# A change to a kernel

A Trainium2 kernel in raw Bass. Each change is traced through the code before it is run; then its result is given, and at the end why.

## The inputs

From the reference program:

~~~python
kernel_name = 'mk_gnn_resnorm_d4_gnn_r8_0bbd6f'
~~~

The reference program's inputs, by name, type and shape:

~~~text
x: float32 [12500, 128]
src: int32 [200000]
dst: int32 [200000]
L0_gnn_W1_l: float32 [128, 128]
L0_gnn_b1: float32 [128]
L0_gnn_W1_r: float32 [128, 128]
L0_gnn_W2_l: float32 [128, 128]
L0_gnn_b2: float32 [128]
L0_gnn_W2_r: float32 [128, 128]
L1_gnn_eps: float32 [1]
L1_gnn_W1: float32 [128, 128]
L1_gnn_b1: float32 [128]
L1_gnn_g1: float32 [128]
L1_gnn_beta1: float32 [128]
L1_gnn_W2: float32 [128, 128]
L1_gnn_b2: float32 [128]
L1_gnn_g2: float32 [128]
L1_gnn_beta2: float32 [128]
L2_gnn_W: float32 [128, 256]
L2_gnn_b: float32 [128]
L3_gnn_W: float32 [128, 128]
L3_gnn_a: float32 [1, 256]
~~~

## The kernel

This version passes the check below. Parts that the changes do not touch are left out, as marked.

~~~python
import concourse.bass as bass
from concourse import mybir
from contextlib import ExitStack
P = 128
D = 128
N_NODES = 12500
N_EDGES = 200000
J = 8
CHUNK = P * J
CHUNKS = -(-N_EDGES // CHUNK)
EDGES = CHUNKS * CHUNK
COLS = CHUNKS * J
BLOCKS = -(-N_NODES // P)
NODES = BLOCKS * P
PAD_NODE = NODES - 1
STEPS = 3 * BLOCKS + 1
EMPTY = STEPS - (CHUNKS + BLOCKS - 1)
ACC_BLOCKS = BLOCKS + EMPTY
TURNS = CHUNKS - 1
RING = 4
LAPS = CHUNKS // RING
ROW = D + 2
G = 2
GROUPS = BLOCKS // G
W = G * P
LOT = 7
LOTS = BLOCKS // LOT
DST_SHIFT = 14
BLOCK_SHIFT = 7
BIG = 3.0e38
LN_EPS = 1e-5
BN_EPS = 1e-5
LRELU_SLOPE = 0.2
SAGE1, SAGE2, GIN, EDGE, GAT = range(5)
WALKS_BEFORE = {SAGE1: 0, SAGE2: 1, GIN: 2, GAT: 3}
SCATTER_AFTER = {SAGE1: 3, SAGE2: 13, GIN: 30, EDGE: 3}
PLAIN_TURNS = 2
COUNT_TURNS = -(-BLOCKS // 4)
# ... lines 39 to 44 stand in the diff
assert NODES <= 1 << DST_SHIFT and 1 << BLOCK_SHIFT == P
class Tally:
    def __init__(self, engine, sem):
        self.engine, self.sem, self.n, self.offset = engine, sem, 0, 0
    def up(self, instruction):
        self.n += 1
        instruction.then_inc(self.sem, 1)
    def done(self):
        self.engine.wait_ge(self.sem, self.offset + self.n)
    def link(self, instruction):
        self.up(instruction)
        self.done()
    def enter(self, i, per):
        self.at, self.per, self.offset = self.n, per, i * per
    def leave(self, times):
        assert self.n - self.at == self.per, (self.n - self.at, self.per)
        self.n = self.at + self.per * times
        self.offset = 0
def gnn(nc, A, out):
    fp32, bf16, i32 = mybir.dt.float32, mybir.dt.bfloat16, mybir.dt.int32
    ALU, ACT = mybir.AluOpType, mybir.ActivationFunctionType
    ds = bass.ds
    with ExitStack() as ctx:
        def sb(name, shape, dt=fp32):
            return ctx.enter_context(nc.sbuf_tensor(name, shape, dt))
        def sem(name):
            return ctx.enter_context(nc.semaphore(name))
        def dram(name, shape, dt=fp32):
# ... lines 73 to 82 left out
        col_dram = dram("col_dram", (EDGES,), i32)
        p_dram = dram("p_dram", (NODES,))
        acc = sb("acc", [P, ACC_BLOCKS, D + 1])
        X = sb("X", [P, BLOCKS, D])
        Y = sb("Y", [P, ACC_BLOCKS * D])
        key = sb("key", [P, COLS], mybir.dt.int16)
        ring = sb("ring", [P, RING * J, ROW])
        onehot = sb("onehot", [P, 3, J, P])
        work = sb("work", [P, 2, J * P])
# ... lines 92 to 112 left out
        chunk_at = sb("chunk_at", [1, 2, STEPS], i32)
        steps_to = sb("steps_to", [1, 2, CHUNKS], i32)
        count = sb("count", [P, 4 * COUNT_TURNS])
        offs = sb("offs", [P, BLOCKS])
        inv = sb("inv", [P, BLOCKS])
        deg = sb("deg", [P, BLOCKS])
        lone = sb("lone", [P, BLOCKS])
        last_i = sb("last_i", [P, BLOCKS], i32)
        pick_idx = sb("pick_idx", [P, 2, LOT], i32)
        mv = sb("mv", [P, BLOCKS, 2])
        rstd = sb("rstd", [P, BLOCKS])
        lmv = sb("lmv", [P, LOT, 2])
        lstat = sb("lstat", [P, LOT, 6])
        bn = sb("bn", [P, 2, 4])
        ps = ctx.enter_context(nc.psum_tensor("ps", [P, 8, 512], fp32))
        Yn = Y[:, 0:NODES].rearrange("p (b f) -> p b f", f=D)
        acc_flat = acc[:, :, :].rearrange("p b f -> p (b f)")
        acc_z = acc[:, 0:BLOCKS, 0:D]
        acc_wh = acc_flat[:, 0:BLOCKS * ROW].rearrange("p (b r) -> p b r", r=ROW)
        iota_i = acc_flat[:, 0:STEPS].bitcast(i32)
# ... lines 133 to 140 stand in the diff
        fed_b = work4[:, :, 0:2 * G, :]
        turned_b = work4[:, :, 2 * G:4 * G, :]
        rowsT = hot[:, 0:2, :]
        products = work[:, 0, :].rearrange("p (j n) -> p j n", n=P)
        score = work[:, 1, 0:3 * J].rearrange("p (a j) -> p a j", j=J)
        maxT = work[:, :, :]
        starts_b = hot[:, 2, :].bitcast(bf16).rearrange("p (a n) -> p a n", a=2)
        lot_a = hot[:, 0, 0:LOT * D].rearrange("p (b f) -> p b f", f=D)
        lot_ps = ps[:, 0:2, :].rearrange("p a n -> p (a n)")[:, 0:LOT * D].rearrange("p (b f) -> p b f", f=D)
        lot_b = hot[:, 1, 0:LOT * D].rearrange("p (b f) -> p b f", f=D)
        lot_c = hot[:, 2, 0:LOT * D].rearrange("p (b f) -> p b f", f=D)
        stats = hot[:, 2, 0:GROUPS * 6].rearrange("p (g t) -> p g t", t=6)
        before = work[:, 0, 0:STEPS].bitcast(bf16).rearrange("p (a k) -> p a k", a=2)
        SORT = NODES - 4 * COLS
        spare, place, place_i, _ = (Y[:, SORT + i * COLS:SORT + (i + 1) * COLS] for i in range(4))
        h_lot = (lot_a, lot_c)
        e_lot = (lot_b, work[:, 0, 0:LOT * D].rearrange("p (b f) -> p b f", f=D))
        bucket, mine = spare.bitcast(bf16)[:, 0:COLS], spare.bitcast(bf16)[:, COLS:2 * COLS]
        is_start = Y[:, SORT + 3 * COLS:SORT + 4 * COLS]
        raw_dst, raw_prev, raw_src, raw_key = (Y[:, i * COLS:(i + 1) * COLS].bitcast(i32) for i in range(4))
        rank = ps[:, 3:7, :].rearrange("p a n -> p (a n)")[:, 0:COLS]
        OWN_BANK, TURN_BANK, MIX_BANK, SIDE_BANK = 0, 3, 5, 7
        def by_chunk(v):
            return v.rearrange("(c p j) -> p c j", p=P, j=J)
        def as_chunks(v):
            return v.rearrange("p (c j) -> p c j", j=J)
        S = {n: sem(n) for n in """
            samples_loaded keys_loaded src_loaded marks_loaded consts_loaded iotas ready_consts counted
# ... lines 169 to 177 stand in the diff
            for n in ("idx_here", "gathered", "scattered", "place_here", "row_stored"))
        picked = [sem(f"picked{a}") for a in range(2)]
        starts_here = [sem(f"starts_here{a}") for a in range(2)]
        fed, turned, copied, mixed, used, stored = (
            {n: sem(f"{w}_{n}") for n in ("sage1", "sage2", "gin1", "gin2", "gin3", "edge", "gat")}
            for w in ("fed", "turned", "copied", "mixed", "used", "stored"))
        idx_src = {q: by_chunk(A["src"]) for q in (SAGE1, SAGE2, GIN, EDGE)}
        idx_src[GAT] = by_chunk(col_dram)
        table = {SAGE1: A["x"], SAGE2: h1_rows, GIN: x1_rows, EDGE: z_rows, GAT: wh_rows}
# ... lines 187 to 192 stand in the diff
                for half in (1, 0):
                    body(2 * i + 2 - half, half)
            if last:
                last(GROUPS - 1, 0)
        def staged(engine, make, use, chain=None, per=0):
            make(0, 0)
            make(1, 1)
            make(2, 0)
            use(0, 0)
            with engine.Fori(0, (GROUPS - 3) // 2) as i:
                if chain:
                    chain.enter(i, 2 * per)
# ... lines 205 to 207 left out
                if chain:
                    chain.leave((GROUPS - 3) // 2)
            use(GROUPS - 2, 1)
            use(GROUPS - 1, 0)
        block = ctx.enter_context(nc.Block())
        @block.sync
        def _(sp):
            def load(dst, src, s):
                sp.dma_start(dst, src).then_inc(S[s], 16)
# ... lines 217 to 223 left out
            def announce(q, r, lap):
                sp.wait_ge(gathered[r], 16 * J * (q * LAPS + lap + 1))
                sp.sem_inc(S["chunks_here"], 1)
# ... lines 227 to 236 left out
            def feed_scatter(q):
# ... lines 238 to 240 left out
                with sp.Fori(lap0, lap0 + n - 1) as lap:
                    for r in range(RING):
                        sp.wait_ge(scattered[r], 16 * J * (lap + 1))
                        settle(sp)
                        stage_place(r, (lap + 1) * RING + r)
                for r in range(RING):
                    sp.wait_ge(scattered[r], 16 * J * (lap0 + n))
# ... lines 248 to 254 left out
            for i in range(RING):
                at = slice(i * LAPS, (i + 1) * LAPS)
# ... lines 257 to 269 left out
            sp.wait_ge(S["pair_out"], 16)
            sp.wait_ge(S["starts_out"], 16)
            sp.wait_ge(S["place_out"], 16)
            feed_scatter(SAGE1)
            first_idx(SAGE2)
            sp.wait_ge(stored["sage1"], 16 * GROUPS)
# ... lines 276 to 286 left out
            def store_max(r, c):
                sp.dma_start(max_rows.rearrange("(c p j) f -> c p j f", p=P, j=J)[ds(c, 1), :, :, :]
                             .rearrange("o p j f -> p (o j) f"),
                             ring[:, r * J:(r + 1) * J, 0:D]).then_inc(row_stored[r], 16)
            def edge_chunk(c, lap, r, first=False, refill=True):
# ... lines 292 to 294 left out
                if not first or r >= 1:
                    sp.wait_ge(S["scanned"], c)
                    settle(sp)
                if refill or r < RING - 1:
                    load_starts((r + 1) % 2, c + 1)
                if not first or r >= 2:
                    sp.wait_ge(S["back_copied"], c - 1)
                    settle(sp)
                    store_max((r - 2) % RING, c - 2)
            sp.wait_ge(used["edge"], 1)
            load_starts(0, 0)
            for r in range(RING):
                edge_chunk(r, 0, r, first=True)
            with sp.Fori(1, LAPS - 1) as lap:
                for r in range(RING):
                    edge_chunk(lap * RING + r, lap, r)
            for r in range(RING):
                edge_chunk(CHUNKS - RING + r, LAPS - 1, r, refill=False)
            for c in (CHUNKS - 2, CHUNKS - 1):
                sp.wait_ge(S["back_copied"], c + 1)
                store_max(c % RING, c)
# ... lines 316 to 324 stand in the diff
                load(samp[:, 0:1], firsts[1:P + 1, 0:1], "sorted_samples")
# ... lines 326 to 346 stand in the diff
            sp.dma_start(out[full * P:N_NODES, :], X[0:N_NODES - full * P, full, :]).then_inc(S["out_stored"], 16)
            sp.wait_ge(S["out_stored"], 16 * (LOTS + 1))
        @block.gpsimd
        def _(pool):
            pool.iota(iota_i[:, :], [[1, STEPS]], base=0, channel_multiplier=0).then_inc(S["iotas"], 1)
            pool.iota(part_i[:, :], [[1, 1]], base=0, channel_multiplier=1).then_inc(S["iotas"], 1)
            def gather_chunk(q, r):
                cols = ROW if q == GAT else D
                for j in range(J):
                    pool.indirect_dma_start(
                        ring[:, r * J + j, 0:cols], None, table[q],
                        bass.IndirectOffsetOnAxis(idx_ring[:, r, j:j + 1], 0)).then_inc(gathered[r], 16)
            def gathers(q):
                for r in range(RING):
                    if q != GAT:
                        pool.wait_ge(idx_here[r], 16 * (q * LAPS + 1))
                    gather_chunk(q, r)
                if q != EDGE:
                    pool.wait_ge(S["src_tabled" if q == GAT else "tabled"], 2)
                with pool.Fori(1, LAPS) as lap:
                    for r in range(RING):
                        pool.wait_ge(idx_here[r], 16 * (q * LAPS + lap + int(q != GAT)))
# ... lines 369 to 375 left out
                        pool.sem_inc(S["pool_turn"], 1)
                        gather_chunk(q, r)
            def scatters(q):
                with pool.Fori(scatter_from[q], scatter_from[q] + SCATTER_AFTER[q]) as lap:
                    for r in range(RING):
                        pool.wait_ge(place_here[r], 32 * (lap + 1))
                        pool.sem_inc(S["pool_turn"], 1)
# ... lines 383 to 388 left out
            pool.wait_ge(stored["sage1"], 16 * GROUPS)
            gathers(SAGE2)
            scatters(SAGE2)
            pool.wait_ge(S["x1_out"], 16 * LOTS)
            gathers(GIN)
            scatters(GIN)
            pool.wait_ge(stored["edge"], 16 * GROUPS)
            gathers(EDGE)
            for r in range(RING):
                pool.wait_ge(row_stored[r], 16 * LAPS)
            with pool.Fori(0, LOTS // 2) as i:
                for half in range(2):
                    pool.wait_ge(S["pick_ready"], 2 * i + half + 1)
                    pool.sem_inc(S["pool_turn"], 1)
                    for b in range(LOT):
                        pool.indirect_dma_start(
                            ring[:, half * J + b, 0:D], None, max_rows,
                            bass.IndirectOffsetOnAxis(pick_idx[:, half, b:b + 1], 0)
                        ).then_inc(picked[half], 16)
            scatters(EDGE)
# ... lines 409 to 414 stand in the diff
                return nc.tensor.matmul(o, lhsT, rhs, start=start, stop=stop)
            def turn(o, a):
                return nc.tensor.transpose(o, a, ident[:, :])
            def path_sum(done):
                mm(ps[0:1, SIDE_BANK, 0:STEPS], ones_bf[:, :], before[:, 0, :], stop=False)
                mm(ps[0:1, SIDE_BANK, 0:STEPS], ones_bf[0:TURNS - P, :], before[0:TURNS - P, 1, :],
                   start=False).then_inc(done, 1)
            def walk(q, between=None):
                side = int(q == GAT)
                base = WALKS_BEFORE[q] * STEPS
                def step(k, buf):
                    c = pe.value_load(chunk_at[0:1, side, ds(k, 1)], min_val=0, max_val=CHUNKS - 1)
                    pe.wait_ge(S["chunks_here"], c + (q * CHUNKS + 1))
# ... lines 428 to 431 left out
                    for j in range(J):
                        last = mm(ps[:, buf, 0:D + 1], onehot[:, buf, j, :],
# ... lines 434 to 446 left out
            def dense(n, turn_of, mix_of):
# ... lines 448 to 450 left out
                def last(g, half):
                    if n in ("sage2", "gin1"):
                        pe.wait_ge(used[n], GROUPS - 2)
# ... lines 454 to 457 left out
            def turn_sage(n):
                def f(g, half):
                    pe.wait_ge(fed[n], g + 1)
# ... lines 461 to 465 left out
            def mix_sage(n, layer):
                def f(g, half):
                    pe.wait_ge(copied[n], g + 1)
                    o = bank(MIX_BANK, half)
                    for i in range(G):
                        at = o[:, i * D:(i + 1) * D]
# ... lines 472 to 474 left out
                    last.then_inc(mixed[n], 1)
                return f
            def turn_nodes(n):
                def f(g, half):
                    pe.wait_ge(fed[n], g + 1)
# ... lines 480 to 483 left out
            def mix_gin(n, w):
                def f(g, half):
                    pe.wait_ge(copied[n], g + 1)
                    mm(bank(MIX_BANK, half)[:, 0:W], w[:, :],
                       turned_b[:, half, 0:G, :].rearrange("p i n -> p (i n)")).then_inc(mixed[n], 1)
                return f
            def mix_nodes(n, w, w_own, bias=None):
                def f(g, half):
                    pe.wait_ge(copied[n], g + 1)
                    pe.wait_ge(used[n], g + 1)
# ... lines 494 to 496 left out
                    for i in range(G):
                        at = bank(OWN_BANK, half)[:, i * D:i * D + own]
# ... lines 499 to 501 left out
                    last.then_inc(mixed[n], 1)
# ... lines 503 to 507 left out
            def sum_counts():
                pe.wait_ge(S["consts_loaded"], 16 * CONSTS)
                mm(ps[:, SIDE_BANK - 1, 0:2], wts["at"][:, :], a_cols[:, :]).then_inc(S["wa_mm"], 1)
                pe.wait_ge(S["counted"], 1)
                mm(ps[:, SIDE_BANK, 0:BLOCKS], below[:, :], count[:, 0:BLOCKS])
                mm(ps[:, SIDE_BANK, P:P + BLOCKS], ones[:, :], count[:, 0:BLOCKS]).then_inc(S["counted_mm"], 1)
# ... lines 514 to 516 left out
            mm(ps[:, SIDE_BANK, 3 * P:3 * P + BLOCKS], ones[:, :], deg[:, :]).then_inc(S["counted_mm"], 1)
# ... lines 518 to 523 left out
            def turn_back(g, half):
# ... lines 525 to 527 left out
                last.then_inc(mixed["gin3"], 1)
            grouped(pe, turn_back)
            dense("edge", turn_nodes("edge"), mix_nodes("edge", w_edge[:, 0:D], w_edge[:, D:2 * D], edge_bias[:, :]))
            def rows_turn(c, r):
                pe.wait_ge(S["chunks_here"], c + (EDGE * CHUNKS + 1))
# ... lines 533 to 535 left out
                last.then_inc(S["rows_turned"], 1)
            def back_turn(c, r):
                pe.wait_ge(S["scanned"], c + 1)
                for j in range(J):
                    last = turn(ps[:, 4 + 2 * (r % 2) + j // 4, (j % 4) * P:(j % 4 + 1) * P],
                                maxT[:, r % 2, :].rearrange("f (p j) -> f j p", j=J)[:, j, :])
                last.then_inc(S["back_turned"], 1)
            def mix_gat(g, half):
                pe.wait_ge(copied["gat"], g + 1)
                for i in range(G):
                    last = mm(bank(MIX_BANK, half)[:, i * W:i * W + D + 2], turned_b[:, half, i, :], w_gat[:, :])
                last.then_inc(mixed["gat"], 1)
            pe.wait_ge(used["edge"], GROUPS + 1)
            rows_turn(0, 0)
            for r in range(1, RING):
                rows_turn(r, r)
                back_turn(r - 1, r - 1)
            with pe.Fori(1, LAPS) as lap:
                for r in range(RING):
                    rows_turn(lap * RING + r, r)
# ... lines 556 to 575 stand in the diff
                    act.wait_ge(turned[n], g + 1)
                    nc.scalar.copy(turned_b[:, half, 0:width, :].rearrange("p q n -> p (q n)"),
                                   ps[:, TURN_BANK + half, 0:width * P]).then_inc(copied[n], 1)
                return f
            def dense(first, use):
                def both(g, half):
                    first(g, half)
                    use(g - 1, 1 - half)
                grouped(act, both, first=first, last=use)
            def store_group(n, rows, src, cols):
                act.dma_start(rows.rearrange("(g b p) f -> g p b f", p=P, b=G)[ds(cols, 1), :, :, :]
                              .rearrange("o p b f -> p (o b) f"), src).then_inc(stored[n], 16)
            def use_sage1(g, half):
                act.wait_ge(mixed["sage1"], g + 1)
                to = acc[:, ds(g * G, G), 0:D]
                nc.scalar.activation(to, ps[:, MIX_BANK + half, 0:W].rearrange("p (i f) -> p i f", i=G),
                                     ACT.Relu).then_inc(used["sage1"], 1)
                act.wait_ge(used["sage1"], g + 1)
# ... lines 594 to 597 left out
            for i in range(RING):
                at = slice(i * LAPS, (i + 1) * LAPS)
# ... lines 600 to 606 left out
            for i in range(X_PARTS):
                at = slice(i * 2 * LOT, (i + 1) * 2 * LOT)
# ... lines 609 to 616 left out
            with act.Fori(0, LOTS) as m:
                act.wait_ge(S["normed"], m + 1)
                act.dma_start(x1_rows.rearrange("(m b p) f -> m p b f", b=LOT, p=P)[ds(m, 1), :, :, :]
                              .rearrange("o p b f -> p (o b) f"),
                              X[:, ds(m * LOT, LOT), :]).then_inc(S["x1_out"], 16)
            grouped(act, copy_turned("gin1", G))
            root()
            def normed_relu(n, layer):
                def f(g, half):
                    act.wait_ge(used[n], g + 1)
                    nc.scalar.activation(turned_b[:, half, 0:G, :].rearrange("p q n -> p (q n)"),
                                         Y[:, ds(g * W, W)], ACT.Relu, bias=bn[:, layer, 3:4],
                                         scale=bn[:, layer, 2:3]).then_inc(copied[n], 1)
                return f
            act.wait_ge(S["gin_ready"], 1)
            grouped(act, normed_relu("gin2", 0))
            root()
            act.wait_ge(S["gin_ready"], 2)
            grouped(act, normed_relu("gin3", 1))
            root()
            def use_edge(g, half):
                act.wait_ge(mixed["edge"], g + 1)
# ... lines 639 to 652 left out
            def rows_copy(c, r):
                act.wait_ge(S["rows_turned"], c + 1)
                nc.scalar.copy(rowsT[:, r % 2, :].rearrange("f (p j) -> f j p", j=J),
                               ps[:, 2 * (r % 2):2 * (r % 2) + 2, :].rearrange("f a (j p) -> f (a j) p", p=P)
                               ).then_inc(S["rows_copied"], 1)
            def back_copy(c, r):
                act.wait_ge(S["back_turned"], c + 1)
                a = 4 + 2 * (r % 2)
                nc.scalar.copy(ring[:, r * J:(r + 1) * J, 0:D],
                               ps[:, a:a + 2, :].rearrange("p a (j f) -> p (a j) f", f=D)
# ... lines 663 to 667 left out
            with act.Fori(1, LAPS) as lap:
# ... lines 669 to 671 left out
            back_copy(CHUNKS - 1, RING - 1)
            root()
            def use_gat(g, half):
                act.wait_ge(mixed["gat"], g + 1)
                frm = ps[:, MIX_BANK + half, :].rearrange("p (i f) -> p i f", i=G)
                nc.scalar.copy(inv[:, ds(g * G, G)], frm[:, :, D]).then_inc(used["gat"], 1)
                chain.up(nc.scalar.copy(acc_wh[:, ds(g * G, G), 0:D], frm[:, :, 0:D]))
# ... lines 679 to 684 stand in the diff
                for j in range(J):
                    at = onehot[:, n % 3, j, :]
                    last = nc.scalar.mul(at, at, score[:, n % 3, j:j + 1])
                last.then_inc(S["weights_ready"], 1)
            weigh(0, 0)
            with act.Fori(0, BLOCKS // 2) as i:
                chain.enter(i, 6)
# ... lines 692 to 713 stand in the diff
                        up(v.tensor_scalar(samp[0:n, a:a + 1], samp[0:n, a:a + 1], mask, BLOCK_SHIFT,
                                           ALU.bitwise_and, ALU.logical_shift_right))
                    else:
                        up(v.tensor_scalar(samp[0:n, a:a + 1], samp[0:n, a:a + 1], BLOCK_SHIFT, None,
                                           ALU.logical_shift_right))
                if mask:
                    link(v.tensor_scalar(srow[:, 0:TURNS], srow[:, 0:TURNS], mask, BLOCK_SHIFT,
                                         ALU.bitwise_and, ALU.logical_shift_right))
# ... lines 722 to 724 left out
                up(v.scalar_tensor_tensor(out=sampf[:, 0:1], in0=samp[:, 0:1], scalar=0.0, in1=part_f[:, :],
                                          op0=ALU.add, op1=ALU.add))
                up(v.scalar_tensor_tensor(out=sampf[0:TURNS - P, 1:2], in0=samp[0:TURNS - P, 1:2],
                                          scalar=float(P), in1=part_f[0:TURNS - P, :], op0=ALU.add, op1=ALU.add))
                link(v.scalar_tensor_tensor(out=steps_to[:, side, 0:TURNS], in0=srow[:, 0:TURNS], scalar=1.0,
                                            in1=iota_f[0:1, 0:TURNS], op0=ALU.add, op1=ALU.add))
                up(v.tensor_scalar(before[:, 0, :], iota_f[:, :], sampf[:, 0:1], None, ALU.is_gt))
                v.tensor_scalar(before[0:TURNS - P, 1, :], iota_f[0:TURNS - P, :], sampf[0:TURNS - P, 1:2],
                                None, ALU.is_gt).then_inc(tabled, 1)
                dve.wait_ge(mm_done, 1)
                v.tensor_copy(chunk_at[:, side, :], ps[0:1, SIDE_BANK, 0:STEPS]).then_inc(tabled, 1)
# ... lines 736 to 746 left out
            def add_step(q, k, buf, c=None):
# ... lines 748 to 752 left out
                v.tensor_tensor(to, to, ps[:, buf, 0:D + 1], ALU.add).then_inc(S["acc_done"], 1)
            def clear_acc():
                v.memset(acc[:, :, :], 0.0).then_inc(S["acc_done"], 1)
# ... lines 756 to 780 left out
            def walk_gat():
                def step(k, n, c, c_next_at, c_before=None):
# ... lines 783 to 787 left out
                    chain.done()
                    up(v.tensor_tensor(products, onehot[:, buf, :, :],
                                       Y[:, ds(b * P, P)].unsqueeze(1).to_broadcast([P, J, P]), ALU.mult))
                    if c_before is not None:
                        add_step(GAT, k - 2, (n - 2) % 3, c_before)
                    chain.done()
                    link(v.tensor_reduce(score[:, buf, :], products, mybir.AxisListType.X, ALU.add))
                    dve.wait_ge(S["chunks_here"], c + (GAT * CHUNKS + 1))
                    link(v.tensor_tensor(score[:, buf, :], score[:, buf, :],
                                         ring[:, ds((c & (RING - 1)) * J, J), D + 1], ALU.add))
                    v.scalar_tensor_tensor(out=score[:, buf, :], in0=score[:, buf, :], scalar=LRELU_SLOPE,
                                           in1=score[:, buf, :], op0=ALU.mult, op1=ALU.max
                                           ).then_inc(S["scores_ready"], 1)
                    return c_next
                def run(ks, offset):
                    cs = {ks[0] - 2: chunk_of(1, offset + ks[0] - 2), ks[0] - 1: chunk_of(1, offset + ks[0] - 1),
# ... lines 804 to 812 stand in the diff
                step(1, 1, c, False)
                with dve.Fori(0, (STEPS - 7) // 6) as i:
                    chain.enter(i, 6 * 4)
                    run(range(2, 8), 6 * i)
                    chain.leave((STEPS - 7) // 6)
                run(range(6 * ((STEPS - 7) // 6) + 2, STEPS), 0)
                add_step(GAT, STEPS - 2, (STEPS - 2) % 3)
                add_step(GAT, STEPS - 1, (STEPS - 1) % 3)
                dve.wait_ge(S["acc_done"], 4 * (STEPS + 1))
            def norm_stats(at, n, first_block):
                settle(dve)
                for i in range(n):
                    up(v.bn_stats(lstat[:, i, :], at(i)))
                chain.done()
                settle(dve)
                for i in range(n):
# ... lines 829 to 860 stand in the diff
                    for i in range(G):
                        last = norm_block(g * G + i, fed_b[:, half, i, :])
                    return last
                def norm(g, half):
                    feed(n, make)(g, half)
                    for i in range(G):
                        norm_block(g * G + i)
                staged(dve, norm, out_of)
            def chained_groups(body, per, first=None, last=None):
                (first or body)(0, 0)
                with dve.Fori(0, (GROUPS - 1) // 2) as i:
                    chain.enter(i, 2 * per)
                    for half in (1, 0):
                        body(2 * i + 2 - half, half)
                    chain.leave((GROUPS - 1) // 2)
                if last:
                    last(GROUPS - 1, 0)
            def feed(n, make):
                def f(g, half):
                    if not isinstance(g, int) or g > 1:
                        dve.wait_ge(turned[n], g - 1)
                    make(g, half).then_inc(fed[n], 1)
# ... lines 883 to 903 left out
            dve.sem_inc(S["ready_consts"], 1)
# ... lines 905 to 933 left out
            def bucket_starts():
                other_constants()
                dve.sem_inc(S["counted"], 1)
# ... lines 937 to 954 left out
            def places():
                v.tensor_scalar(place_i.bitcast(i32), place, -1.0, None, ALU.add).then_inc(S["place_ready"], 1)
# ... lines 957 to 963 left out
            v.tensor_scalar(lone[:, :], deg[:, :], 1.0, None, ALU.min).then_inc(S["degrees_ready"], 1)
# ... lines 965 to 977 left out
            dve.wait_ge(stored["sage1"], 16 * GROUPS)
            walk(SAGE2)
            def sage2_out(g, half):
                dve.wait_ge(mixed["sage2"], g + 1)
                v.scalar_tensor_tensor(out=x_group(g), in0=mix_out(half), scalar=0.0, in1=x_group(g),
                                       op0=ALU.max, op1=ALU.add).then_inc(used["sage2"], 1)
                dve.wait_ge(used["sage2"], g + 1)
# ... lines 985 to 999 left out
            def gin_out(n, layer):
                def f(g, half):
                    dve.wait_ge(mixed[n], g + 1)
                    ins = v.tensor_scalar(Y[:, ds(g * W, W)], ps[:, MIX_BANK + half, 0:W],
                                          vecs[:, 3 * layer:3 * layer + 1], None, ALU.add)
                    ins.then_inc(used[n], 1)
                    dve.wait_ge(used[n], g + (1 if n == "gin1" else 2))
# ... lines 1007 to 1009 left out
            def gin_scale(layer):
                chain.done()
                link(v.bn_aggr(bn[:, layer, 0:2], stats[:, :, :].rearrange("p g t -> p (g t)")))
                v.tensor_scalar(bn[:, layer, 1:2], bn[:, layer, 1:2], BN_EPS, None, ALU.add).then_inc(S["sqrt_in"], 1)
                roots[0] += 1
                dve.wait_ge(S["sqrt_out"], roots[0])
# ... lines 1016 to 1018 left out
                v.tensor_tensor(bn[:, layer, 3:4], vecs[:, 3 * layer + 2:3 * layer + 3], bn[:, layer, 3:4],
                                ALU.subtract).then_inc(S["gin_ready"], 1)
            staged(dve, feed("gin1", gin_in), gin_out("gin1", 0), chain, 1)
            gin_scale(0)
            dve.sem_inc(used["gin2"], 1)
# ... lines 1024 to 1032 left out
            dve.sem_inc(used["gin3"], 1)
            def gin3_out(g, half):
                dve.wait_ge(mixed["gin3"], g + 1)
                v.tensor_tensor(x_group(g), x_group(g), mix_out(half), ALU.add).then_inc(used["gin3"], 1)
                dve.wait_ge(used["gin3"], g + 2)
# ... lines 1038 to 1040 left out
            dve.sem_inc(used["edge"], 1)
            def edge_own(g, half):
                dve.wait_ge(mixed["edge"], g + 1)
                v.tensor_copy(Yn[:, ds(g * G, G), :], mix_out(half, OWN_BANK)).then_inc(used["edge"], 1)
            norm_groups("edge", edge_own)
            def scan_max(c, r, lap, first=False):
                a = r % 2
                dve.wait_ge(starts_here[a], 16 * (2 * lap + r // 2 + 1))
                if not first:
                    dve.wait_ge(S["scanned"], c)
                    if not isinstance(c, int) or c >= 2:
                        dve.wait_ge(S["back_turned"], c - 1)
                dve.wait_ge(S["rows_copied"], c + 1)
                v.tensor_tensor_scan(out=maxT[:, a, :], data0=starts_b[:, a, :], data1=rowsT[:, a, :],
                                     initial=-BIG if first else maxT[:, 1 - a, J * P - 1:J * P],
                                     op0=ALU.min, op1=ALU.max).then_inc(S["scanned"], 1)
# ... lines 1057 to 1061 left out
            def pick(m, half):
                v.tensor_copy(pick_idx[:, half, :], last_i[:, ds(m * LOT, LOT)]).then_inc(S["pick_ready"], 1)
            def edge_out(m, half, turn):
                dve.wait_ge(picked[half], 16 * LOT * (turn + 1))
                xs = X[:, ds(m * LOT, LOT), :]
# ... lines 1067 to 1071 left out
                settle(dve)
                link(v.copy_predicated(lot_c, lot_b.bitcast(i32), lot_ps))
                link(v.tensor_tensor(xs, xs, lot_c, ALU.add))
                norm_stats(lambda i: X[:, ds(m * LOT + i, 1), :].rearrange("p o f -> p (o f)"), LOT, m * LOT)
            dve.wait_ge(S["back_copied"], CHUNKS)
            pick(0, 0)
            with dve.Fori(0, LOTS // 2 - 1) as i:
                chain.enter(i, 2 * (6 + 2 * LOT))
# ... lines 1080 to 1082 left out
                edge_out(2 * i + 1, 1, i)
                chain.leave(LOTS // 2 - 1)
            pick(LOTS - 1, 1)
            edge_out(LOTS - 2, 0, LOTS // 2 - 1)
            edge_out(LOTS - 1, 1, LOTS // 2 - 1)
            up(v.memset(acc_wh[:, :, D:D + 1], 1.0))
            norm_groups("gat", lambda g, half: None)
# ... lines 1090 to 1136 stand in the diff
    import numpy as np
    import concourse.bacc as bacc
    from concourse.bass_utils import run_bass_kernel_spmd as run
    def flat(a):
        return np.ascontiguousarray(np.asarray(a))
    x, src, dst = flat(x), flat(src), flat(dst)
    pad = np.full(EDGES - N_EDGES, PAD_NODE, src.dtype)
    arrays = {
        "x": np.concatenate([x, np.zeros((NODES - N_NODES, D), x.dtype)]),
# ... lines 1146 to 1165 left out
~~~

## The check

Each version is built for the chip and then run in the instruction-level simulator with its race detector on. The run must end, and the outputs must be finite and agree with the reference within bounds. A version can fail by a data race, a semaphore race, a deadlock, NaN or inf, wrong values, a read of memory that it has not written, or a refusal by the build. The simulator fills memory that was never written with NaN and refuses most reads of bytes that still belong to an earlier tile. The race detector takes semaphore waits and drains, with what follows from them, as order. Queue order serves between TensorE's matmuls and transposes, except in the row-tile case below; on another engine it does not order a compute instruction's write after an earlier compute instruction's read, whatever the distance. It also counts as data races, when nothing orders them, two engines on one PSUM bank and 32-partition quadrant, reads included; two matmuls from different row tiles of one tiling mode into one bank and quadrant; and two Pool instructions in which different Q7 cores both read or both write the same 16 partitions, the cores being counted from each operand's start partition. A wait on an engine's compute instruction covers its earlier compute instructions. Most reads of SBUF or PSUM bytes last written under another tensor's name are refused, padding included.

## Change 1, to the kernel above

~~~diff
--- before.py
+++ after.py
@@ -39,6 +39,8 @@
 RANK_TURNS = BLOCKS // 3
 LAST_RANKS = BLOCKS % 3
 X_PARTS = LOTS // 2
+HALF = LOTS // 2
+DVE_LOTS = 4
 CONSTS = 15 + X_PARTS
 assert PLAIN_TURNS + COUNT_TURNS + 2 * RANK_TURNS + 1 < BLOCKS and LAST_RANKS
 assert CHUNKS % RING == 0 and BLOCKS % G == 0 and GROUPS % 2 == 1 and EMPTY >= 0
@@ -133,8 +135,8 @@
         wts["at"] = Y[:, NODES:NODES + D]
         scan_b = mv[:, :, :].rearrange("p b t -> p (b t)")[:, 0:BLOCKS]
         hot = onehot[:, :, :, :].rearrange("p a j n -> p a (j n)")
-        words = Y[:, 0:COLS].bitcast(i32)
-        words_src = Y[:, COLS:2 * COLS].bitcast(i32)
+        words = (work[:, :, :].rearrange("p a n -> p (a n)")
+                 [:, 2 * J * P - COLS:2 * J * P].bitcast(i32))
         words_dst = (onehot[:, :, :, :].rearrange("p a j n -> p (a j n)")
                      [:, 3 * J * P - COLS:3 * J * P].bitcast(i32))
         work4 = work[:, :, :].rearrange("p a (q f) -> p a q f", f=P)
@@ -169,9 +171,9 @@
             counted_mm tables_mm tabled src_tables_mm src_tabled chunks_here onehot_ready steps_done acc_done
             dve_chain act_chain pool_turn degrees_ready place_ready place_out starts_ready starts_out pair_ready
             pair_out h1_loaded first_words first_idx_ready words_loaded words_ready sorted_samples
-            col_out sqrt_in sqrt_out settled normed x1_out gin_ready rows_turned rows_copied scanned back_turned
+            col_out cols_out sqrt_in sqrt_out settled normed x1_out gin_ready rows_turned rows_copied scanned back_turned
             back_copied pick_ready scores_ready weights_ready p_turned p_row p_out p_loaded wa_mm h_ready
-            e_ready out_stored
+            e_ready out_stored inverses_ready lot_out scales_ready lot_centred pool_normed
             """.split()}
         idx_here, gathered, scattered, place_here, row_stored = (
             [sem(f"{n}{r}") for r in range(RING)]
@@ -187,6 +189,8 @@
         scatter_from = {q: sum(n for r, n in SCATTER_AFTER.items() if r < q) for q in SCATTER_AFTER}
         def settle(engine):
             engine.sem_inc(S["settled"], 1)
+        def wide(t, n):
+            return t.unsqueeze(2).to_broadcast([P, t.shape[1], n])
         def grouped(engine, body, first=None, last=None):
             (first or body)(0, 0)
             with engine.Fori(0, (GROUPS - 1) // 2) as i:
@@ -316,9 +320,9 @@
             for r in range(RING):
                 sp.wait_ge(row_stored[r], 16 * LAPS)
             feed_scatter(EDGE)
-            sp.wait_ge(fed["gat"], 1)
             by_place = by_chunk(sorted_dram.rearrange("e o -> (e o)"))
             load(pair_ring[:, :, :], by_place[:, 0:RING, :], "first_words")
+            sp.wait_ge(mixed["gat"], GROUPS)
             load(as_chunks(words), by_place, "words_loaded")
             firsts = sorted_dram.rearrange("(c e) o -> c (e o)", e=CHUNK)
             with nc.allow_non_contiguous_dma(reason="one word per chunk"):
@@ -326,21 +330,24 @@
                 load(samp[0:TURNS - P, 1:2], firsts[P + 1:CHUNKS, 0:1], "sorted_samples")
                 load(srow[0:1, 0:TURNS], firsts[1:CHUNKS, 0:1].rearrange("c o -> o c"), "sorted_samples")
             sp.wait_ge(S["words_ready"], 1)
-            load(by_chunk(col_dram), as_chunks(words_dst), "col_out")
-            sp.wait_ge(S["p_row"], 1)
-            load(p_dram.rearrange("(b p) -> b p", p=P), lot_a.rearrange("p b f -> p (b f)")[0:BLOCKS, 0:P], "p_out")
+            load(by_chunk(col_dram)[:, 0:LAPS, :], as_chunks(words_dst)[:, 0:LAPS, :], "col_out")
             sp.wait_ge(S["p_out"], 16)
             load(Y[:, 0:NODES], p_dram.partition_broadcast(P), "p_loaded")
+            load(by_chunk(col_dram)[:, LAPS:CHUNKS, :], as_chunks(words_dst)[:, LAPS:CHUNKS, :], "cols_out")
             sp.wait_ge(S["col_out"], 16)
             feed_gathers(GAT)
             full = N_NODES // P
-            with sp.Fori(0, LOTS - 1) as m:
-                sp.wait_ge(S["normed"], LOTS + m + 1)
-                settle(sp)
-                sp.dma_start(out[0:(LOTS - 1) * LOT * P, :].rearrange("(m b p) f -> m p b f", b=LOT, p=P)
-                             [ds(m, 1), :, :, :].rearrange("o p b f -> p (o b) f"),
-                             X[:, ds(m * LOT, LOT), :]).then_inc(S["out_stored"], 16)
-            sp.wait_ge(S["normed"], 2 * LOTS)
+            def store_lots(first, n, sem, before):
+                with sp.Fori(0, n) as m:
+                    sp.wait_ge(S[sem], m + (before + 1))
+                    settle(sp)
+                    sp.dma_start(out[0:(LOTS - 1) * LOT * P, :].rearrange("(m b p) f -> m p b f", b=LOT, p=P)
+                                 [ds(m + first, 1), :, :, :].rearrange("o p b f -> p (o b) f"),
+                                 X[:, ds(m * LOT + first * LOT, LOT), :]).then_inc(S["out_stored"], 16)
+            store_lots(0, HALF, "pool_normed", 0)
+            store_lots(HALF, DVE_LOTS, "normed", LOTS)
+            store_lots(HALF + DVE_LOTS, HALF - DVE_LOTS - 1, "pool_normed", HALF)
+            sp.wait_ge(S["pool_normed"], LOTS - DVE_LOTS)
             b0 = (LOTS - 1) * LOT
             sp.dma_start(out[b0 * P:full * P, :].rearrange("(b p) f -> p b f", p=P),
                          X[:, b0:full, :]).then_inc(S["out_stored"], 16)
@@ -409,6 +416,35 @@
             pool.wait_ge(S["first_idx_ready"], 1)
             pool.wait_ge(stored["gat"], 16 * GROUPS)
             gathers(GAT)
+            def gat_mean(m):
+                at = slice(m * LOT, (m + 1) * LOT)
+                nc.gpsimd.tensor_tensor(h_lot[m % 2], acc[:, at, 0:D], wide(inv[:, at], D), ALU.mult
+                                        ).then_inc(S["h_ready"], 1)
+            def norm_lot(m, n, between=None):
+                at = slice(m * LOT, (m + 1) * LOT)
+                nc.gpsimd.tensor_tensor(X[:, at, :], X[:, at, :], wide(mv[:, at, 0], D), ALU.subtract
+                                        ).then_inc(S["lot_centred"], 1)
+                if between:
+                    between()
+                pool.wait_ge(S["lot_centred"], n + 1)
+                nc.gpsimd.tensor_tensor(X[:, at, :], X[:, at, :], wide(rstd[:, at], D), ALU.mult
+                                        ).then_inc(S["pool_normed"], 1)
+            def next_mean(m):
+                pool.wait_ge(S["lot_out"], m - 1)
+                gat_mean(m)
+            pool.wait_ge(S["inverses_ready"], 1)
+            gat_mean(0)
+            gat_mean(1)
+            for m in range(2, HALF + 2):
+                next_mean(m)
+            pool.wait_ge(S["scales_ready"], 1)
+            for m in range(HALF + 2, LOTS):
+                norm_lot(m - (HALF + 2), m - (HALF + 2), lambda: next_mean(m))
+            for m in range(HALF - 2, HALF):
+                norm_lot(m, m)
+            pool.wait_ge(S["scales_ready"], 2)
+            for m in range(HALF + DVE_LOTS, LOTS):
+                norm_lot(m, m - DVE_LOTS)
         @block.tensor
         def _(pe):
             def mm(o, lhsT, rhs, start=True, stop=True):
@@ -556,20 +592,20 @@
                     back_turn(lap * RING + r - 1, (r - 1) % RING)
             back_turn(CHUNKS - 1, RING - 1)
             dense("gat", turn_nodes("gat"), mix_gat)
+            pe.wait_ge(used["gat"], GROUPS)
+            turn(ps[0:BLOCKS, SIDE_BANK - 1, 0:P], inv[:, :]).then_inc(S["p_turned"], 1)
             pe.wait_ge(S["src_tabled"], 1)
             path_sum(S["src_tables_mm"])
-            pe.wait_ge(S["src_tabled"], 2)
-            pe.wait_ge(used["gat"], GROUPS)
-            turn(ps[0:BLOCKS, SIDE_BANK, 0:P], inv[:, :]).then_inc(S["p_turned"], 1)
             walk(GAT)
         @block.scalar
         def _(act):
             chain = Tally(act, S["act_chain"])
             roots = [0]
-            def root():
+            def root(what=None):
                 roots[0] += 1
                 act.wait_ge(S["sqrt_in"], roots[0])
-                what = bn[:, 0, 1:2] if roots[0] == 2 else bn[:, 1, 1:2] if roots[0] == 3 else rstd[:, :]
+                if what is None:
+                    what = bn[:, 0, 1:2] if roots[0] == 2 else bn[:, 1, 1:2] if roots[0] == 3 else rstd[:, :]
                 nc.scalar.activation(what, what, ACT.Sqrt).then_inc(S["sqrt_out"], 1)
             def copy_turned(n, width):
                 def f(g, half):
@@ -679,6 +715,9 @@
                 chain.link(nc.scalar.copy(acc_wh[:, ds(g * G, G), D + 1:D + 2], frm[:, :, D + 1:D + 2]))
                 store_group("gat", wh_rows, acc_wh[:, ds(g * G, G), :], g)
             looped_dense(copy_turned("gat", G), use_gat, 2)
+            act.wait_ge(S["p_row"], 1)
+            act.dma_start(p_dram.rearrange("(b p) -> b p", p=P), lot_a.rearrange("p b f -> p (b f)")[0:BLOCKS, 0:P]
+                          ).then_inc(S["p_out"], 16)
             def weigh(k, n):
                 act.wait_ge(S["scores_ready"], k + 1)
                 chain.link(nc.scalar.activation(score[:, n % 3, :], score[:, n % 3, :], ACT.Exp, scale=-1.0))
@@ -692,22 +731,25 @@
                 for n in range(1, 7):
                     weigh(6 * i + n, n)
                 chain.leave(BLOCKS // 2)
-            with act.Fori(0, LOTS // 2) as i:
-                chain.enter(i, 2)
-                for n in range(2):
-                    act.wait_ge(S["h_ready"], 2 * i + n + 1)
-                    chain.link(nc.scalar.activation(e_lot[n], h_lot[n], ACT.Relu, scale=-1.0))
-                    nc.scalar.activation(e_lot[n], e_lot[n], ACT.Exp, scale=-1.0).then_inc(S["e_ready"], 1)
-                chain.leave(LOTS // 2)
-            root()
+            def exp_lot(m, n):
+                act.wait_ge(S["h_ready"], m + 1)
+                chain.link(nc.scalar.activation(e_lot[n], h_lot[n], ACT.Relu, scale=-1.0))
+                nc.scalar.activation(e_lot[n], e_lot[n], ACT.Exp, scale=-1.0).then_inc(S["e_ready"], 1)
+            for half in range(2):
+                at = half * HALF
+                with act.Fori(0, HALF // 2) as i:
+                    chain.enter(i, 2)
+                    for n in range(2):
+                        exp_lot(2 * i + (at + n), (at + n) % 2)
+                    chain.leave(HALF // 2)
+                exp_lot(at + HALF - 1, (at + HALF - 1) % 2)
+                root(rstd[:, at * LOT:(at + HALF) * LOT])
         @block.vector
         def _(dve):
             v = nc.vector
             chain = Tally(dve, S["dve_chain"])
             up, link = chain.up, chain.link
             roots = [0]
-            def wide(t, n):
-                return t.unsqueeze(2).to_broadcast([P, t.shape[1], n])
             def path_tables(side, mask, tabled, mm_done):
                 for a, n in ((0, P), (1, TURNS - P)):
                     if mask:
@@ -804,9 +846,7 @@
                           ks[0]: chunk_of(1, offset + ks[0])}
                     for k in ks:
                         cs[k + 1] = step(offset + k, k, cs[k], k != ks[-1], cs[k - 2])
-                dve.wait_ge(stored["gat"], 16 * GROUPS)
-                clear_acc()
-                dve.wait_ge(S["col_out"], 16)
+                dve.wait_ge(S["cols_out"], 16)
                 dve.wait_ge(S["p_out"], 16)
                 dve.wait_ge(S["p_loaded"], 16)
                 c = step(0, 0, chunk_of(1, 0), True)
@@ -829,32 +869,32 @@
                     up(v.bn_aggr(lmv[:, i, :], lstat[:, i, :]))
                 chain.done()
                 up(v.tensor_copy(mv[:, ds(first_block, n), :], lmv[:, 0:n, :]))
-            def norm_scale():
+            def norm_scale(at=slice(0, BLOCKS)):
                 chain.done()
-                v.tensor_scalar(rstd[:, :], mv[:, :, 1], LN_EPS, None, ALU.add).then_inc(S["sqrt_in"], 1)
+                v.tensor_scalar(rstd[:, at], mv[:, at, 1], LN_EPS, None, ALU.add).then_inc(S["sqrt_in"], 1)
                 roots[0] += 1
                 dve.wait_ge(S["sqrt_out"], roots[0])
-                link(v.reciprocal(rstd[:, :], rstd[:, :]))
+                link(v.reciprocal(rstd[:, at], rstd[:, at]))
             def norm_block(b, to=None):
                 at = X[:, ds(b, 1), :].rearrange("p o f -> p (o f)")
                 return v.tensor_scalar(at if to is None else to, at, mv[:, ds(b, 1), 0:1].rearrange("p o t -> p (o t)"),
                                        rstd[:, ds(b, 1)], ALU.subtract, ALU.mult)
-            def norm_lots():
+            def norm_lots(first=0, n=LOTS):
                 def less_mean(m):
-                    xs = X[:, ds(m * LOT, LOT), :]
-                    up(v.tensor_tensor(xs, xs, wide(mv[:, ds(m * LOT, LOT), 0], D), ALU.subtract))
+                    at = ds(m * LOT + first * LOT, LOT)
+                    up(v.tensor_tensor(X[:, at, :], X[:, at, :], wide(mv[:, at, 0], D), ALU.subtract))
                 def scaled(m):
-                    xs = X[:, ds(m * LOT, LOT), :]
-                    v.tensor_tensor(xs, xs, wide(rstd[:, ds(m * LOT, LOT)], D), ALU.mult).then_inc(S["normed"], 1)
+                    at = ds(m * LOT + first * LOT, LOT)
+                    v.tensor_tensor(X[:, at, :], X[:, at, :], wide(rstd[:, at], D), ALU.mult).then_inc(S["normed"], 1)
                 less_mean(0)
-                with dve.Fori(1, LOTS) as m:
+                with dve.Fori(1, n) as m:
                     chain.enter(m - 1, 1)
                     chain.done()
                     less_mean(m)
                     scaled(m - 1)
-                    chain.leave(LOTS - 1)
+                    chain.leave(n - 1)
                 chain.done()
-                scaled(LOTS - 1)
+                scaled(n - 1)
             def norm_groups(n, out_of):
                 norm_scale()
                 def make(g, half):
@@ -1090,47 +1130,50 @@
             dve.wait_ge(S["first_words"], 16)
             v.tensor_scalar(idx_ring[:, :, :], pair_ring[:, :, :], DST_SHIFT, None,
                             ALU.logical_shift_right).then_inc(S["first_idx_ready"], 1)
+            up(v.memset(Y[:, NODES:ACC_BLOCKS * D], 0.0))
+            dve.wait_ge(S["p_turned"], 1)
+            v.tensor_copy(lot_a.rearrange("p b f -> p (b f)")[0:BLOCKS, 0:P], ps[0:BLOCKS, SIDE_BANK - 1, 0:P]
+                          ).then_inc(S["p_row"], 1)
+            dve.wait_ge(stored["gat"], 16 * GROUPS)
+            clear_acc()
             dve.wait_ge(S["words_loaded"], 16)
             v.tensor_scalar(words_dst, words, DST_SHIFT, None, ALU.logical_shift_right).then_inc(S["words_ready"], 1)
-            up(v.tensor_scalar(words_src, words, (1 << DST_SHIFT) - 1, None, ALU.bitwise_and))
-            dve.wait_ge(mixed["gat"], GROUPS)
+            dve.wait_ge(S["words_ready"], 1)
+            link(v.tensor_scalar(words, words, (1 << DST_SHIFT) - 1, None, ALU.bitwise_and))
+            up(v.tensor_copy(key[:, :], words))
             dve.wait_ge(S["sorted_samples"], 16 * 3)
             path_tables(1, (1 << DST_SHIFT) - 1, S["src_tabled"], S["src_tables_mm"])
-            link(v.tensor_copy(key[:, :], words_src))
-            up(v.memset(Y[:, NODES:ACC_BLOCKS * D], 0.0))
-            dve.wait_ge(S["p_turned"], 1)
-            v.tensor_copy(lot_a.rearrange("p b f -> p (b f)")[0:BLOCKS, 0:P], ps[0:BLOCKS, SIDE_BANK, 0:P]
-                          ).then_inc(S["p_row"], 1)
+            chain.done()
             walk_gat()
             pad_at = acc[:, BLOCKS - 1, D:D + 1]
             link(v.scalar_tensor_tensor(out=pad_at, in0=part_f[:, :], scalar=float(N_NODES % P), in1=pad_at,
                                         op0=ALU.is_ge, op1=ALU.add))
             link(v.reciprocal(inv[:, :], acc[:, 0:BLOCKS, D]))
+            dve.sem_inc(S["inverses_ready"], 1)
             up(v.tensor_scalar(deg[:, :], inv[:, :], 0.0, None, ALU.mult))
-            def gat_mean(m, half):
-                v.tensor_tensor(h_lot[half], acc[:, ds(m * LOT, LOT), 0:D], wide(inv[:, ds(m * LOT, LOT)], D),
-                                ALU.mult).then_inc(S["h_ready"], 1)
-            def gat_out(m, half):
+            def gat_out(m, n):
                 xs = X[:, ds(m * LOT, LOT), :]
                 dve.wait_ge(S["e_ready"], m + 1)
-                link(v.scalar_tensor_tensor(out=h_lot[half], in0=h_lot[half], scalar=0.0, in1=e_lot[half],
+                link(v.scalar_tensor_tensor(out=h_lot[n], in0=h_lot[n], scalar=0.0, in1=e_lot[n],
                                             op0=ALU.max, op1=ALU.add))
-                link(v.scalar_tensor_tensor(out=xs, in0=h_lot[half], scalar=-1.0, in1=xs, op0=ALU.add, op1=ALU.add))
+                v.scalar_tensor_tensor(out=xs, in0=h_lot[n], scalar=-1.0, in1=xs, op0=ALU.add, op1=ALU.add
+                                       ).then_inc(S["lot_out"], 1)
+                dve.wait_ge(S["lot_out"], m + 1)
                 norm_stats(lambda i: X[:, ds(m * LOT + i, 1), :].rearrange("p o f -> p (o f)"), LOT, m * LOT)
             chain.done()
-            gat_mean(0, 0)
-            with dve.Fori(0, LOTS // 2 - 1) as i:
-                chain.enter(i, 2 * (3 + 2 * LOT))
-                for n in range(2):
-                    gat_mean(2 * i + n + 1, 1 - n)
-                    gat_out(2 * i + n, n)
-                chain.leave(LOTS // 2 - 1)
-            gat_mean(LOTS - 1, 1)
-            gat_out(LOTS - 2, 0)
-            gat_out(LOTS - 1, 1)
-            norm_scale()
-            link(v.tensor_tensor(rstd[:, :], rstd[:, :], deg[:, :], ALU.add))
-            norm_lots()
+            for half in range(2):
+                at = half * HALF
+                with dve.Fori(0, HALF // 2) as i:
+                    chain.enter(i, 2 * (2 + 2 * LOT))
+                    for n in range(2):
+                        gat_out(2 * i + (at + n), (at + n) % 2)
+                    chain.leave(HALF // 2)
+                gat_out(at + HALF - 1, (at + HALF - 1) % 2)
+                blocks = slice(at * LOT, (at + HALF) * LOT)
+                norm_scale(blocks)
+                link(v.tensor_tensor(rstd[:, blocks], rstd[:, blocks], deg[:, blocks], ALU.add))
+                dve.sem_inc(S["scales_ready"], 1)
+            norm_lots(HALF, DVE_LOTS)
 def kernel(x, src, dst, L0_gnn_W1_l, L0_gnn_b1, L0_gnn_W1_r, L0_gnn_W2_l, L0_gnn_b2, L0_gnn_W2_r,
            L1_gnn_eps, L1_gnn_W1, L1_gnn_b1, L1_gnn_g1, L1_gnn_beta1, L1_gnn_W2, L1_gnn_b2, L1_gnn_g2,
            L1_gnn_beta2, L2_gnn_W, L2_gnn_b, L3_gnn_W, L3_gnn_a):
~~~

### Trace

1. Hunks in order.
 - Constants HALF=7, DVE_LOTS=4.
 - `words` moves from Y to work columns 480:2048; `words_src` goes.
 - New semaphores: cols_out, inverses_ready, lot_out, scales_ready, lot_centred, pool_normed. `wide` moves outward.
 - sync: the `fed["gat"]` wait goes, `mixed["gat"]` guards the words load, the col_dram store is split, the p_dram store leaves, and final stores become three loops.
 - gpsimd: takes over gat_mean and ten lots of normalising.
 - tensor: `turn` goes to bank 6 ahead of path_sum; `pe.wait_ge(S["src_tabled"], 2)` goes.
 - scalar: stores p_dram; exp loops and root are split in halves.
 - vector: clear_acc moves earlier, the key copy moves ahead of path_tables, and the tail is halved.

2. Sizes: CHUNKS=196, COLS=1568, BLOCKS=98, STEPS=295, LAPS=49, GROUPS=49, LOTS=14. `words` takes work 2048-1568=480 to 2048. `before` takes 0:295, so path_tables(1) leaves the words alone. `words_dst` takes onehot 1504:3072; the p row takes hot slot 0, 0:128. These are disjoint.

3. Is work free when the words arrive? Its last users are fed_b and turned_b. `sp.wait_ge(mixed["gat"], GROUPS)` counts 49 mixes, each after `copied`, which follows `turned` and `fed`. PE reads and ACT and DVE writes are covered.

4. first_words now follows feed_scatter(EDGE), which ends in `sp.wait_ge(scattered[r], 16 * J * (lap0 + n))`. SCATTER_AFTER sums to 3+13+30+3=49=LAPS, so sorted_dram is complete.

5. Does bank 6 collide with use_gat's later reads? Group 48 uses half 0, bank 5; bank 6 held group 47, whose last copy is a `chain.link`, waited before group 48. `pe.wait_ge(used["gat"], GROUPS)` follows it, and also covers every inv column. DVE reads bank 6 after p_turned, and the walk buffers are low banks. No conflict.

6. col_dram: chunks 0..48 come under col_out, 49..195 under cols_out, and sync waits only col_out before feed_gathers. Chunk 49 belongs to lap 12. Its index load follows earlier gathers, which refill slots the walk has released; DVE enters the walk after `dve.wait_ge(S["cols_out"], 16)`. The exact release lines 369-375 are left out.

7. DVE no longer waits on col_out, while that store reads onehot 1504:1896, in slot 1. Step 0 uses slot 0 and waits chunks_here ≥ 4*196+1. That increment comes from sync inside feed_gathers(GAT), after `sp.wait_ge(S["col_out"], 16)`. Step 1 is therefore ordered behind it, as far as the printed part of step shows.

8. p path: p_turned, DVE copy, p_row, ACT DMA, p_out, then the Y load. ACT reaches its p_row wait after used gat is complete, so there is no cycle. The Y tail memset starts at NODES, outside the load.

9. DVE words: words_ready is waited before the in-place AND, the AND is linked, then the key copy is `up`. `chain.done()` after path_tables covers key before products overwrites work.

10. chunk_at[:, 1, :] is written by `v.tensor_copy(chunk_at[:, side, :], ps[0:1, SIDE_BANK, 0:STEPS]).then_inc(tabled, 1)`, the second src_tabled increment. Who orders PE's read? Before, `pe.wait_ge(S["src_tabled"], 2)` did. Now PE runs wait 1, path_sum, walk(GAT). In step the first line is `c = pe.value_load(chunk_at[0:1, side, ds(k, 1)]...)`; the chunks_here wait comes after and needs c. DVE starts its copy only when path_sum has completed, so PE's load at k=0 meets it at once. used["gat"], waited earlier, comes from ACT and says nothing of this copy. Later waits cannot cover the first load. Lines 434-446 of walk are left out; nothing printed there waits on src_tabled, though the Pool counterpart in gathers is printed.

11. The same bytes on DVE: formerly `link(v.tensor_copy(key...))` after path_tables also covered the chunk_at copy. Now `chain.done()` waits on the last `up`, the before[:, 0] write, issued ahead of the copy. cols_out, p_out and p_loaded do not depend on the copy. `chunk_of(1, 0)` reads chunk_at next. Lines 736-746 are left out and could hold a wait. The Trainium skill's VectorE page says that AWS's compiler treats a same-engine read after write as needing a semaphore, so queue position is no substitute.

12. Pool tail: next_mean(m) waits lot_out m-1, freeing h_lot[m%2] from lot m-2. For m=2 it waits 1; for m=8, 7, reached before scales_ready 1; for m=13, 12. Norm lots are 0..4 interleaved, 5, 6, then 11, 12, 13 with n=7,8,9. pool_normed ends at 10=LOTS-4. Operands are SBUF only, which suits an engine without PSUM access. acc and onehot are free through acc_done and inverses_ready.

13. ACT: e_lot parity (at+n)%2 gives lot 7 → 1, lot 8 → 0, matching h_lot. Its rewrite of e_lot follows h_ready, hence lot_out. Root sits between halves on both engines, so there is no deadlock.

14. Tallies: gat_out has 1 link, 7+7 stats and 1 copy =16, matching 2+2*7. norm_lots has 1 per trip over 3 trips. Stores: 7+4+2+2=15=LOTS+1; normed thresholds are 15..18; pool thresholds are 1..7, 8, 9, 10.

15. Weighing: layouts, banks, counts and the Pool hand-off all close. What stays open on the printed lines is PE's value_load of chunk_at, whose only printed guard has been deleted, with DVE's own read next. The forecast is a data race on chunk_at at the start of the GAT walk. The doubt is a wait inside the unseen part of walk, which would make the deleted one needed only for bank 7.

Verdict before the run: it fails with a data race (chance of passing: 45 in 100).

### Result

The version read memory that it had not written, or went out of bounds.

~~~text
RuntimeError: Attempt to read data for sbuf tensor chunk_at (id: 39) accessed memory that's uninitialized
~~~

## Trying a fix

Step 10 found it. The message names only `chunk_at` (id: 39), neither engine nor row; row 1's first reader on PE fits, its `src_tabled` wait for 2 being deleted. PE needs that wait back before `walk(GAT)`, and unless lines 736-746, left out, hold a wait, DVE needs one before `chunk_of(1, 0)`.

~~~diff
--- before.py
+++ after.py
@@ -597,4 +597,5 @@
             pe.wait_ge(S["src_tabled"], 1)
             path_sum(S["src_tables_mm"])
+            pe.wait_ge(S["src_tabled"], 2)
             walk(GAT)
         @block.scalar
@@ -1145,4 +1146,5 @@
             path_tables(1, (1 << DST_SHIFT) - 1, S["src_tabled"], S["src_tables_mm"])
             chain.done()
+            dve.wait_ge(S["src_tabled"], 2)
             walk_gat()
             pad_at = acc[:, BLOCKS - 1, D:D + 1]
~~~

`src_tabled` reaches 2 only when the copy into `chunk_at` has completed, so both engines read written bytes. DVE's copy needs only `path_sum`, which PE issues before its wait, so no cycle arises, and no increment or tally changes. The remaining risk is a fault that this early stop hid: the split `col_dram` stores, or the Pool hand-off of `h_lot` and `X`. Their printed counts and waits close, so passing is likely. Chance of passing: 84 in 100.

The patched version passed the check.

The run shows that the two waits together clear the refused read (simulator only, not run on a chip). The message does not say which engine read. That PE needs its wait rests on lines 434-446, which step 10 notes are left out, holding no other; "DVE needs one before `chunk_of(1, 0)`" guesses at lines 736-746 in the same way. DVE's wait is harmless order, since the copy stands earlier in DVE's own stream. PE gives up only loading a chunk number before the copy lands; the rest of the change stays.

## Why change 1 failed

The deciding rule comes from the code and the message: the bytes must be written, and the writer waited for, before the first read. Before the change, `pe.wait_ge(S["src_tabled"], 2)` protected PE's read. The Trainium skill's architecture page says that engines run in parallel and synchronize only through semaphores. A chip is therefore exposed too: unless a left-out line waits, PE could take whatever the row held as a chunk number, for its wait threshold.

The trace in hindsight. Step 10 found the deleted wait and a pair of instructions that fits the message, even that "PE's load at k=0 meets it at once". Step 15 then named "a data race on chunk_at" without asking what row 1 held at that moment. The missing check was the list of earlier writers: `WALKS_BEFORE` puts three walks before GAT, but `side = int(q == GAT)` gives them side 0. The printed call that fills side 1 is `path_tables(1, ...)`, so the refusal of an unwritten read comes first.

Step 11's second suspicion, DVE's own read in `chunk_of(1, 0)`, remains open. The patched version adds a wait there together with PE's, so its pass does not show whether the left-out lines already ordered that read, nor which of the two reads was refused. The recounts in steps 2, 12 and 14 hold.

To carry over. When a wait on a table-building copy is removed, ask whether anything wrote those exact bytes earlier in the kernel. If this is their first write, the reader needs no further event to reach them and the writer, on another engine, still waits for one, expect an uninitialized read ahead of a race report.
